# A change to a kernel

A Trainium2 kernel in raw Bass. Each change is traced through the code before it is run; then its result is given, and at the end why.

## The inputs

From the reference program:

~~~python
kernel_name = 'mk_xattn_ffn_d1_seqx_r4_129f37'
~~~

The reference program's inputs, by name, type and shape:

~~~text
x: float32 [4, 512, 512]
ctx_1024: float32 [4, 512, 256]
L0_xattn_Wq: float32 [128, 256]
L0_xattn_bq: float32 [128]
L0_xattn_Wk: float32 [128, 256]
L0_xattn_bk: float32 [128]
L0_ffn_gate_cp: float32 [8134]
L0_ffn_up_cp: float32 [8134]
L0_ffn_down_cp: float32 [8134]
~~~

## The kernel

This version passes the check below. Parts that the changes do not touch are left out, as marked.

~~~python
import numpy as np
import concourse.bass as bass
from concourse import mybir
from contextlib import ExitStack
BF16 = mybir.dt.np(mybir.dt.bfloat16)
B, TOK, HID, CTX, DK, INTER = 4, 512, 512, 256, 128, 2048
NCTRL = int(INTER * HID / 128.9)
STEP = (NCTRL - 1) / (INTER * HID - 1)
PERIOD = 1 / STEP
P = 128
NT = HID // P
CLS = 4
MT = INTER // P
G_NODES = 4 * CLS + 1
G_FN = 2 * G_NODES
G_K = 3 * G_FN
# ... lines 17 to 19 left out
D_EDGES = (0, 32, 64, 94, 130, 164, 196, 227, 262, 292, 327, 355, 387, 421, 453, 485, 521, 552, 582, 617, 650, 685,
# ... lines 21 to 23 left out
D_CELLS = len(D_EDGES) - 1
D_NODES = len(D_EDGES)
D_LIVE = 64
# ... lines 27 to 34 stand in the diff
S2, S3 = 256.0, 2048.0
EPS = 1e-5
def hermite(u):
# ... lines 38 to 59 left out
    r2 = x**2 - (value * e**2 + slope * 2 * e * width * STEP)
    r3 = x**3 - (value * e**3 + slope * 3 * e**2 * width * STEP)
# ... lines 62 to 64 left out
    first = PERIOD * (1 - (start - np.floor(start)))
# ... lines 66 to 78 left out
    down = (np.searchsorted(D_EDGES, np.arange(INTER), side="right") - 1) % CLS
# ... lines 80 to 86 left out
def constants():
# ... lines 88 to 92 left out
    part = np.arange(G_K) // G_FN
# ... lines 94 to 98 left out
    jump = {2: np.array([0.5, -1, 0, 1, -0.5]), 3: np.array([0.5, -2, 3, -2, 0.5])}
    pick = np.zeros((2, 2, 2, 32, CLS, 2, P))
    r2, r3 = np.zeros((P, INTER)), np.zeros((P, INTER))
# ... lines 102 to 112 left out
        mid, half = (phase.max() + phase.min()) / 2, (phase.max() - phase.min()) / 2
# ... lines 114 to 137 left out
    basis, spread = np.zeros((P, MT, D_LIVE)), np.zeros((HALF, MT, P))
# ... lines 139 to 144 left out
    r2, r3 = np.zeros((P, MT, CLS, 2, BLK)), np.zeros((P, MT, CLS, 2, BLK))
    for m in range(MT):
# ... lines 147 to 152 left out
        spread[k, m, np.arange(P)] = 0.5 / S2
        both = np.stack(cell_residual(tiles[m][:, None], left[k][:, None], right[k][:, None], place[k]))
        both = both.reshape(2, P, CLS, CLS, BLK)
        r2[:, m], r3[:, m] = both[:, :, :, blocks(w)]
        both[:, :, :, blocks(w)] = 0
        if both.any():
# ... lines 159 to 165 stand in the diff
    f32, f32r, bf16, fp16 = mybir.dt.float32, mybir.dt.float32r, mybir.dt.bfloat16, mybir.dt.float16
    ALU, ACT, AX = mybir.AluOpType, mybir.ActivationFunctionType, mybir.AxisListType
    ctx = ExitStack()
    with ctx:
        def sb(name, shape, dt, stack=ctx):
            return stack.enter_context(nc.sbuf_tensor(name, shape, dt))
        def sem(name):
            return ctx.enter_context(nc.semaphore(name))
        wqk = sb("wqk", [P, 2, CTX // P, DK], f32)
# ... lines 175 to 183 left out
        gu_r = [sb(f"{n}_r", [P, CLS, CLS * P], f32r) for n in ("gate", "up")]
        gu_v = [sb(f"{n}_v", [G_K, MT, P], f32r) for n in ("gate", "up")]
        d_v = sb("d_v", [P, 2, HID], f32r)
        d_u = sb("d_u", [P, MT, 2, P], f32r)
        ctxT = sb("ctxT", [P, CTX // P, TOK], f32)
        qk = sb("qk", [P, 2, TOK], f32)
# ... lines 190 to 199 stand in the diff
        bst1, bst2 = sb("bst1", [P, NT, 6], f32), sb("bst2", [P, NT, 6], f32)
        mv1, mv2 = sb("mv1", [P, NT, 2], f32), sb("mv2", [P, NT, 2], f32)
# ... lines 202 to 210 stand in the diff
        basis_f = sb("basis_f", [P, MT, D_LIVE], f32, prep)
        coef = sb("coef", [2 * WROWS, 2, CLS, G_K], f32, prep)
        prod2 = sb("prod2", [P, 2, 2, HID], f32, prep)
        win = sb("win", [P, INTER], f32, prep)
# ... lines 215 to 229 stand in the diff
        inter = sb("inter", [P, 3, TOK], f32)
        il = sb("il", [P, 2, TOK], f32r)
        zd = sb("zd", [P, 2, TOK], f32r)
# ... lines 233 to 239 stand in the diff
            first, n = 2 * w, 16 if w + 1 < CLS else 15
            row = d_u[:, CLS * w:CLS * (w + 1), part]
            if w + 1 < CLS:
                return row.rearrange("p m (q e) -> p m q e", e=8)[:, :, :, first:first + 4]
            return row[:, :, first:first + 8 * n].rearrange("p m (q e) -> p m q e", e=8)[:, :, :, 0:4]
# ... lines 245 to 247 left out
        def in_tiles(psum):
            return psum[0:G_K, :].rearrange("p (w n) -> p w n", w=CLS)
        bank = [ctx.enter_context(nc.psum_tensor(f"bank{n}", [P, 512], f32)) for n in range(8)]
        gbank, ubank, obank = bank[0:2], bank[2:4], bank[0:4]
        zgbank, zdbank = bank[4], bank[5]
        abank = bank[6:8]
# ... lines 254 to 260 stand in the diff
            stats2 mv2_done ve2_done rstd2_done xn2_done xn2T_mm xn2r_done xn2l_done
            wqk_hi wqk_split basis_hi basis_split ctx_hi ctx_split qkl_done
            x1_kept zg_mm zg_hi zg_done g_mm u_mm silu_done mult_done ih_done il_done zd_mm zd_hi zd_done
            out_mm out_added"""
        s = {n: sem(n) for n in names.split()}
        def first(b):
            return isinstance(b, int) and b == 0
        def attention_only(st):
            st.constants()
            st.qk(0)
            for t in range(2):
                st.softmax(0, t)
                st.energy(0, t)
            for a in range(4):
                st.split_windows(a)
                st.powers(a)
# ... lines 277 to 287 stand in the diff
            st.residual(1)
            for t in range(2):
                st.prob_t(0, t)
            st.spread(3)
            st.residual(2)
# ... lines 293 to 315 left out
            st.residual(6)
            st.add_xm(0, 0)
            st.xm(0, 2)
            for u in range(6, 8):
                st.node_weights(u)
            st.residual(7)
# ... lines 322 to 356 stand in the diff
                st.split_ctx(a)
            st.activate(b, 0)
            st.activate(b, 1)
            st.round_inter(b, 0)
            if a is not None:
                st.qk(a)
# ... lines 363 to 466 left out
            if a is not None:
# ... lines 468 to 470 left out
                st.cast_t(a, 2)
            st.down(b, 3, range(MT))
            if a is not None:
                for t in range(2, 4):
                    st.norm_t(a, t)
                st.cast_t(a, 3)
# ... lines 477 to 483 stand in the diff
        @block.sync
        def _(sp):
            def load(dst, name, signal):
                sp.dma_start(dst, d[name]).then_inc(s[signal], 16)
            def load_window(n, name):
                rows = d[name].rearrange("(r q) n -> r (q n)", q=P // WROWS)
                sp.dma_start(win[WROWS * n:WROWS * (n + 1), :], rows).then_inc(s["win_in"], 16)
            load(wqk[:, 1], "wkT", "wqk_in")
            load(wqk[:, 0], "wqT", "wqk_in")
            sp.dma_start(ctxT[:], d["ctxT"][0]).then_inc(s["ctx_in"], 16)
# ... lines 494 to 501 left out
            load(r2g[:], "g_r2", "r_in")
            load(r3g[:], "g_r3", "r_in")
            load(power[:], "g_power", "power_in")
            load(coef[:].rearrange("p u a n -> p u (a n)"), "g_coef", "coef_in")
            load(g_low[:], "g_low", "coef_in")
            load(ident[:], "ident", "ident_in")
# ... lines 508 to 522 stand in the diff
            def fetch(src, b):
                return d[src][bass.ds(b, 1)].rearrange("a p t n -> (a p) t n")
            def batch(b, more):
                sp.wait_ge(s["xn2_done"], NT * (b + 1))
                sp.wait_ge(s["x1_kept"], b + 1)
                sp.dma_start(x[:], fetch("x", b + 1)).then_inc(s["x_in"], 16)
                sp.wait_ge(s["xn2T_mm"], NT * (b + 1))
                sp.dma_start(xT[:], fetch("xT", b + 1)).then_inc(s["xt_in"], 16)
                if more:
                    sp.wait_ge(s["ctx_split"], b + 1)
                    sp.dma_start(ctxT[:], fetch("ctxT", b + 2)).then_inc(s["ctx_in"], 16)
                for t in range(NT):
                    store(b, t)
            sp.wait_ge(s["qk_mm"], 2)
# ... lines 537 to 544 left out
        def _(act):
            class Stages:
# ... lines 547 to 552 left out
                def qk(b):
                    for n in range(2):
                        act.wait_ge(s["qk_mm"], 2 * b + n + 1)
# ... lines 556 to 558 left out
                        dst = qk if first(b) else qk_h
                        nc.scalar.activation(dst[:, n], abank[n][:], ACT.Identity, bias=bqk[:, n:n + 1]).then_inc(s["qk_done"], 1)
                def split_ctx(b):
                    act.wait_ge(s["ctx_in"], 16 * (b + 1))
                    act.wait_ge(s["xm_mm"], NT * b)
                    nc.scalar.activation(ctx_h, ctxT[:], ACT.Copy).then_inc(s["ctx_hi"], 1)
                def split_weights():
                    act.wait_ge(s["wqk_in"], 2 * 16)
                    nc.scalar.activation(wqk_h[:], wqk[:], ACT.Copy).then_inc(s["wqk_hi"], 1)
# ... lines 568 to 573 stand in the diff
                    pass
                def softmax(b, t):
# ... lines 576 to 581 stand in the diff
                    pass
                def scale(b):
                    pass
                def spread(r):
                    pass
                def residual(r):
                    pass
                def prob_t(b, t):
# ... lines 590 to 595 stand in the diff
                    if not (isinstance(b, int) and b == 0):
                        act.wait_ge(s["u_mm"], MT * b)
                    nc.scalar.activation(xh[:], xT[:], ACT.Copy).then_inc(s["xh_done"], 1)
                def powers(a):
                    pass
                def node_weights(u):
                    n, a = u // CLS, u % CLS
                    act.wait_ge(s["node_mm"], u + 1)
                    nc.scalar.activation(gu_v[n][:, a:MT:CLS], in_tiles(bank[4 + u % 2]), ACT.Copy).then_inc(s["node_hi"], 1)
                def down_nodes():
# ... lines 606 to 616 stand in the diff
                    act.wait_ge(s["du_zero"], 1)
                    for w in range(CLS):
                        nc.scalar.activation(live(0, w), live_basis(w), ACT.Copy).then_inc(s["du_hi"], 1)
                def xm(b, t):
                    pass
                def add_xm(b, t):
                    act.wait_ge(s["xm_mm"], NT * b + t + 1)
# ... lines 624 to 628 left out
                    nc.scalar.activation(xm_[:, t % 2], abank[t % 2][:], ACT.Identity, bias=nmr1[:, t:t + 1],
                                         scale=rstd1[:, t:t + 1]).then_inc(s["xm_scaled"], 1)
                def cast_t(b, t):
                    act.wait_ge(s["xn2T_mm"], NT * b + t + 1)
                    nc.scalar.activation(xn2r[:, t], abank[t % 2][:], ACT.Copy).then_inc(s["xn2r_done"], 1)
                def norm_t(b, t):
                    pass
# ... lines 636 to 642 stand in the diff
                def gate_up(b, m):
                    pass
                def activate(b, m):
                    act.wait_ge(s["g_mm"], MT * b + m + 1)
                    if m >= 3:
                        act.wait_ge(s["il_done"], MT * b + m - 2)
                    nc.scalar.activation(inter[:, m % 3], gbank[m % 2][:], ACT.Silu).then_inc(s["silu_done"], 1)
                def round_inter(b, m):
                    act.wait_ge(s["mult_done"], MT * b + m + 1)
                    nc.scalar.activation(ih[:, m], inter[:, m % 3], ACT.Copy).then_inc(s["ih_done"], 1)
                def down_basis(b, m):
                    pass
                def down_split(b):
                    act.wait_ge(s["zd_mm"], MT * (b + 1))
                    act.wait_ge(s["energy_mm"], NT * (b + 1) if isinstance(b, int) and b == B - 1 else NT * (b + 2))
                    nc.scalar.activation(zd[:, 0], zdbank[:], ACT.Copy).then_inc(s["zd_hi"], 1)
                def down(b, t, tiles):
                    pass
                def down_tail(b, t):
                    pass
# ... lines 663 to 665 left out
        def _(dve):
            V = nc.vector
            class Stages:
# ... lines 669 to 684 left out
                def split_ctx(b):
                    dve.wait_ge(s["ctx_hi"], b)
                    V.tensor_tensor(ctx_l, ctxT[:], ctx_h.bitcast(f32), ALU.subtract).then_inc(s["ctx_split"], 1)
                def split_weights():
                    dve.wait_ge(s["wqk_hi"], 1)
                    V.tensor_tensor(wqk_l[:], wqk[:], wqk_h[:].bitcast(f32), ALU.subtract).then_inc(s["wqk_split"], 1)
# ... lines 691 to 693 left out
                def stats(b):
# ... lines 695 to 700 left out
                    for t in range(NT):
                        last = V.bn_aggr(mv1[:, t], bst1[:, t])
                    last.then_inc(s["mv1_done"], 1)
                def mean_shift(b):
                    dve.wait_ge(s["rstd1_done"], b + 1)
                    V.scalar_tensor_tensor(nmr1[:], mv1[:, :, 0], -1.0, rstd1[:], ALU.mult, ALU.mult).then_inc(s["nmr_done"], 1)
                def energy(b, t):
                    pass
                def softmax(b, t):
                    dve.wait_ge(s["energy_mm"], NT * b + t + 1)
                    V.tensor_reduce(nmax[:, t:t + 1], abank[t % 2][:], AX.X, ALU.max, negate=True).then_inc(s["max_done"], 1)
                def scale(b):
                    dve.wait_ge(s["exp_done"], NT * (b + 1))
                    V.reciprocal(rinv[:], rsum[:]).then_inc(s["rinv_done"], 1)
                    dve.wait_ge(s["rinv_done"], b + 1)
                    for t in range(NT):
                        V.tensor_scalar(prob[:, t], prob[:, t], rinv[:, t:t + 1], None, ALU.mult).then_inc(s["prob_done"], 1)
                def spread(r):
                    pass
                def residual(r):
                    dve.wait_ge(s["res_mm"], r + 1)
                    if r == 0:
# ... lines 723 to 743 stand in the diff
                def node_weights(u):
                    n, a = u // CLS, u % CLS
                    if u == 0:
                        dve.wait_ge(s["coef_in"], 2 * 16)
                    dve.wait_ge(s["node_hi"], u + 1)
                    part = gu_v[n][:, a:MT:CLS]
                    V.scalar_tensor_tensor(part, part.bitcast(f32), g_low[:, 1:2], in_tiles(bank[4 + u % 2]), ALU.mult, ALU.add).then_inc(s["node_done"], 1)
                def down_nodes():
                    dve.wait_ge(s["dtap_mul"], 4)
                    V.tensor_tensor(d_coef[:, 0:2], d_coef[:, 0:2], d_coef[:, 2:4], ALU.add).then_inc(s["dtap_sum"], 1)
                    dve.wait_ge(s["dtap_sum"], 1)
                    V.tensor_tensor(d_coef[:, 0], d_coef[:, 0], d_coef[:, 1], ALU.add).then_inc(s["dtap_sum"], 1)
# ... lines 756 to 762 left out
                    V.scalar_tensor_tensor(ja, jb, 2.0, ja, ALU.mult, ALU.add).then_inc(s["jump_d"], 1)
                    V.scalar_tensor_tensor(knots[:, 0], knots[:, 1], -4.0, knots[:, 0], ALU.mult, ALU.add).then_inc(s["jump_c"], 1)
# ... lines 765 to 767 left out
                    V.scalar_tensor_tensor(jb, knots[:, 0], S2 / S3, knots[:, 2], ALU.mult, ALU.add).then_inc(s["jump_d"], 1)
                    for k in range(2):
                        dve.wait_ge(s["jump_hi"], k + 1)
                        V.tensor_tensor(jump[k][HALF:P], (ja, jb)[k][HALF:P], jump[k][HALF:P], ALU.subtract).then_inc(s["jump_split"], 1)
# ... lines 772 to 774 left out
                        V.tensor_tensor(live(1, w), live_basis(w), live(0, w).bitcast(f32), ALU.subtract).then_inc(s["du_done"], 1)
                def xm(b, t):
                    pass
# ... lines 778 to 789 left out
                def cast_t(b, t):
                    dve.wait_ge(s["xn2r_done"], NT * b + t + 1)
                    V.tensor_tensor(xn2l[:, t], abank[t % 2][:], xn2r[:, t].bitcast(f32), ALU.subtract).then_inc(s["xn2l_done"], 1)
                def norm_t(b, t):
                    pass
                def project(b):
                    dve.wait_ge(s["zg_hi"], b + 1)
                    V.scalar_tensor_tensor(zg[:], zg[:].bitcast(f32), g_low[:, 0:1], zgbank[0:G_K, :], ALU.mult, ALU.add).then_inc(s["zg_done"], 1)
                def gate_up(b, m):
                    pass
                def activate(b, m):
                    dve.wait_ge(s["silu_done"], MT * b + m + 1)
                    dve.wait_ge(s["u_mm"], MT * b + m + 1)
                    V.tensor_tensor(inter[:, m % 3], inter[:, m % 3], ubank[m % 2][:], ALU.mult).then_inc(s["mult_done"], 1)
                def round_inter(b, m):
                    pass
                def down_basis(b, m):
                    pass
                def down_split(b):
                    dve.wait_ge(s["zd_hi"], b + 1)
                    V.tensor_tensor(zd[:, 1], zdbank[:], zd[:, 0].bitcast(f32), ALU.subtract).then_inc(s["zd_done"], 1)
                def down(b, t, tiles):
                    pass
                def down_tail(b, t):
                    dve.wait_ge(s["out_mm"], NT * b + t + 1)
                    dve.wait_ge(s["x1_kept"], b + 1)
                    V.tensor_tensor(xres[:, t], xres[:, t], obank[t][:], ALU.add).then_inc(s["out_added"], 1)
# ... lines 817 to 822 left out
        def _(pool):
            G = nc.gpsimd
            class Stages:
# ... lines 826 to 829 left out
                def qk(b):
                    pass
                def split_ctx(b):
                    pass
                def split_weights():
                    pass
                def split_basis():
                    pass
                def stats(b):
                    pool.wait_ge(s["consts_set"], 1)
                    pool.wait_ge(s["mv1_done"], b + 1)
                    G.tensor_tensor(ve1[:], mv1[:, :, 1], eps[:], ALU.add).then_inc(s["ve1_done"], 1)
                    pool.wait_ge(s["ve1_done"], b + 1)
                    G.tensor_tensor(rstd1[:], ve1[:], neghalf[:], ALU.pow).then_inc(s["rstd1_done"], 1)
                def energy(b, t):
                    pass
                def softmax(b, t):
                    pass
                def mean_shift(b):
                    pass
                def scale(b):
                    pass
                def spread(r):
# ... lines 853 to 867 stand in the diff
                    pass
                def split_x(b):
                    pass
                def powers(a):
# ... lines 872 to 874 left out
                    c = slice(a * HID, (a + 1) * HID)
                    G.tensor_tensor(power[:, c], power[:, c], win[0:2 * WROWS, c], ALU.mult).then_inc(s["power_done"], 1)
                def node_weights(u):
                    pass
                def down_nodes():
                    pool.wait_ge(s["dnode_in"], 32)
# ... lines 881 to 887 stand in the diff
                    G.tensor_tensor(jb, knots[:, 3], knots[:, 1], ALU.subtract).then_inc(s["jump_sums"], 1)
                    pool.wait_ge(s["jump_sums"], 2)
                    G.tensor_tensor(knots[:, 0], knots[:, 0], knots[:, 4], ALU.add).then_inc(s["jump_sums"], 1)
                    G.tensor_tensor(knots[:, 1], knots[:, 1], knots[:, 3], ALU.add).then_inc(s["jump_sums"], 1)
# ... lines 892 to 895 left out
                def xm(b, t):
                    pass
                def add_xm(b, t):
                    pool.wait_ge(s["mv2_done"], NT * b + t + 1)
                    G.tensor_tensor(ve2[:, t:t + 1], mv2[:, t, 1:2], eps[:, t:t + 1], ALU.add).then_inc(s["ve2_done"], 1)
                    pool.wait_ge(s["ve2_done"], NT * b + t + 1)
                    G.tensor_tensor(rstd2[:, t:t + 1], ve2[:, t:t + 1], neghalf[:, t:t + 1], ALU.pow).then_inc(s["rstd2_done"], 1)
                def cast_t(b, t):
                    pass
# ... lines 905 to 911 stand in the diff
                    pool.wait_ge(s["out_stored"], 16 * NT * b + 1)
                    G.tensor_tensor(xres[:], x[:], ones[:].broadcast_to([P, NT, HID]), ALU.mult).then_inc(s["x1_kept"], 1)
                def gate_up(b, m):
                    pass
                def activate(b, m):
                    pass
                def round_inter(b, m):
                    pool.wait_ge(s["ih_done"], MT * b + m + 1)
                    if m >= 2:
                        pool.wait_ge(s["zd_mm"], MT * b + m - 1)
                    G.tensor_tensor(il[:, m % 2], inter[:, m % 3], ih[:, m].bitcast(f32), ALU.subtract).then_inc(s["il_done"], 1)
                def down_basis(b, m):
                    pass
                def down_split(b):
                    pass
                def down(b, t, tiles):
                    pass
                def down_tail(b, t):
                    pass
            program(pool, Stages)
        @block.tensor
        def _(pe):
            mm = nc.tensor.matmul
            class Stages:
# ... lines 936 to 956 left out
                def split_ctx(b):
                    pass
                def split_weights():
                    pass
                def split_basis():
                    pass
                def stats(b):
                    pass
                def energy(b, t):
# ... lines 966 to 973 left out
                    if first(b):
                        last = mm(abank[t % 2][:], qk_[:, 0, c], qk_[:, 1], start=True, stop=True)
                    else:
                        mm(abank[t % 2][:], qk_h[:, 0, c], qk_h[:, 1], start=True, stop=False)
                        mm(abank[t % 2][:], qk_l[:, 0, c], qk_h[:, 1], start=False, stop=False)
                        last = mm(abank[t % 2][:], qk_h[:, 0, c], qk_l[:, 1], start=False, stop=True)
                    last.then_inc(s["energy_mm"], 1)
                def softmax(b, t):
                    pass
                def mean_shift(b):
                    pass
                def scale(b):
                    pass
                def residual(r):
                    pass
                def spread(r):
                    if r >= 2:
                        pe.wait_ge(s["res_mul"], 2 * (r - 1))
                    if r < CLS:
# ... lines 993 to 1010 stand in the diff
                        pe.wait_ge(s["prob_done"], NT * (b + 1))
                    if t >= 2:
                        pe.wait_ge(s["pl_done"], NT * b + t - 1)
                    for m in range(NT):
                        last = nc.tensor.transpose(abank[t % 2][:, m * P:(m + 1) * P], prob[:, m, t * P:(t + 1) * P], ident[:])
                    last.then_inc(s["pT_mm"], 1)
                def split_prob(b, t):
                    pass
                def split_x(b):
                    pass
# ... lines 1021 to 1050 left out
                def add_xm(b, t):
                    pass
                def norm_t(b, t):
# ... lines 1054 to 1058 left out
                    for l in range(NT):
                        last = nc.tensor.transpose(abank[t % 2][:, l * P:(l + 1) * P], xn2[:, l, t * P:(t + 1) * P], ident[:])
                    last.then_inc(s["xn2T_mm"], 1)
                def cast_t(b, t):
                    pass
                def project(b):
# ... lines 1065 to 1067 left out
                    for a in range(CLS):
                        pe.wait_ge(s["xn2l_done"], NT * b + a + 1)
                        mm(zgbank[0:G_K, :], g_basis_h[:, a], xn2r[:, a], start=a == 0, stop=False)
                        mm(zgbank[0:G_K, :], g_basis_l[:, a], xn2r[:, a], start=False, stop=False)
                        last = mm(zgbank[0:G_K, :], g_basis_h[:, a], xn2l[:, a], start=False, stop=a == CLS - 1)
                    last.then_inc(s["zg_mm"], 1)
                def gate_up(b, m):
                    w, a = m // CLS, m % CLS
# ... lines 1076 to 1082 stand in the diff
                        if m >= 2:
                            pe.wait_ge(s[read], MT * b + m - 1)
                        mm(dst[m % 2][:], gu_r[n][:, a, w * P:(w + 1) * P], xn2r[:, a], start=True, stop=False)
                    for n, (dst, done) in enumerate(((gbank, "g_mm"), (ubank, "u_mm"))):
                        mm(dst[m % 2][:], gu_v[n][:, m], zg[:], start=False, stop=True).then_inc(s[done], 1)
                def activate(b, m):
                    pass
                def round_inter(b, m):
                    pass
                def down_basis(b, m):
                    if m == 0:
                        pe.wait_ge(s["zd_done"], b)
                    pe.wait_ge(s["ih_done"], MT * b + m + 1)
                    mm(zdbank[:], d_u[:, m, 0], ih[:, m], start=m == 0, stop=False)
                    mm(zdbank[:], d_u[:, m, 1], ih[:, m], start=False, stop=False)
                    pe.wait_ge(s["il_done"], MT * b + m + 1)
                    mm(zdbank[:], d_u[:, m, 0], il[:, m % 2], start=False, stop=m == MT - 1).then_inc(s["zd_mm"], 1)
                def down_split(b):
                    pass
                def down(b, t, tiles):
                    if t == 0:
# ... lines 1104 to 1109 stand in the diff
                        mm(in_blocks(obank[t][:], m // CLS), ih[:, m, t * P:(t + 1) * P], d_r[:, m], start=m == 0, stop=False, skip_group_check=True)
                def down_tail(b, t):
                    if t == 0:
                        pe.wait_ge(s["zd_done"], b + 1)
                    for z, v in ((0, 0), (0, 1), (1, 0)):
                        last = mm(obank[t][:], zd[:, z, t * P:(t + 1) * P], d_v[:, v], start=False, stop=(z, v) == (1, 0), skip_group_check=True)
                    last.then_inc(s["out_mm"], 1)
            qk_, spread_ = qk, spread
            program(pe, Stages)
def kernel(x, ctx_1024, L0_xattn_Wq, L0_xattn_bq, L0_xattn_Wk, L0_xattn_bk, L0_ffn_gate_cp, L0_ffn_up_cp, L0_ffn_down_cp):
# ... lines 1120 to 1122 left out
    x, ctx_1024, wq, bq, wk, bk, gate, up, down = (np.asarray(a) for a in (
# ... lines 1124 to 1141 left out
~~~

## The check

Each version is built for the chip and then run in the instruction-level simulator with its race detector on. The run must end, and the outputs must be finite and agree with the reference within bounds. A version can fail by a data race, a semaphore race, a deadlock, NaN or inf, wrong values, a read of memory that it has not written, or a refusal by the build. The simulator fills memory that was never written with NaN and refuses most reads of bytes that still belong to an earlier tile.

## Change 1, to the kernel above

~~~diff
--- before.py
+++ after.py
@@ -27,8 +27,8 @@
 BLK = P // CLS
 SHIFT = 7
 STRIP = CLS * 2 * BLK
-PAIRS = MT // 2
-RES = 2 * CLS + PAIRS
+GATE_RES = 2 * CLS
+RING = 4
 LAG = 3
 HALF = 64
 WIDTH = PERIOD / 4
@@ -159,7 +159,8 @@
             raise ValueError("a break outside its blocks")
     c["d_basis"] = basis.reshape(P, MT * D_LIVE).astype(np.float32)
     c["d_spread"] = np.tile(spread.reshape(HALF, INTER), (2, 1)).astype(BF16)
-    c["d_r2"], c["d_r3"] = (r.reshape(P, MT * STRIP).astype(np.float16) for r in (r2, r3))
+    both = np.stack([r.reshape(P, MT, STRIP) for r in (r2, r3)], 2).astype(np.float16)
+    c["d_r"] = both.reshape(P, MT * 2 * STRIP)
     c["ident"] = np.eye(P, dtype=np.float32)
     return c, at, hidden, tiles
 def xattn_spline_ffn_kernel(nc: bass.Bass, d, out: bass.AP):
@@ -190,10 +191,15 @@
         x = sb("x", [P, NT, HID], f32)
         xT = sb("xT", [P, NT, TOK], f32)
         xh = sb("xh", [P, NT, TOK], f32r)
+        later = ExitStack()
+        prod_d = sb("prod_d", [P, RING, 2, STRIP], f32, later)
+        rd_b, rd_a = (sb(f"rd_{n}", [P, MT // 2, 2, STRIP], fp16, later) for n in "ba")
+        later.close()
         xl = sb("xl", [P, NT, TOK], f32r)
         prob = sb("prob", [P, NT, TOK], f32)
         ph = sb("ph", [P, NT, TOK], f32r)
         pl = sb("pl", [P, NT, TOK], f32r)
+        spread = sb("spread", [P, MT, P], bf16)
         nmax = sb("nmax", [P, NT], f32)
         rsum = sb("rsum", [P, NT], f32)
         rinv = sb("rinv", [P, NT], f32)
@@ -202,9 +208,9 @@
         ve1, ve2 = sb("ve1", [P, NT], f32), sb("ve2", [P, NT], f32)
         rstd1, rstd2 = sb("rstd1", [P, NT], f32), sb("rstd2", [P, NT], f32)
         nmr1 = sb("nmr1", [P, NT], f32)
-        xn2, xn2r, xn2l, xm = xT, xh, pl, qk
+        xn2, xn2r, xn2l, xm = xT, xh, xl, qk
         g_basis = qk[:].rearrange("p a n -> p (a n)")[:, 0:CLS * G_K].rearrange("p (a n) -> p a n", a=CLS)
-        ctx_h, ctx_l = xl[:, 0:2], xl[:, 2:4]
+        ctx_h, ctx_l = pl[:, 0:2], pl[:, 2:4]
         prep = ExitStack()
         power = sb("power", [2 * WROWS, INTER], f32, prep)
         pick = sb("pick", [P, 2, CLS, 2, P], bf16, prep)
@@ -215,15 +221,9 @@
         win_h, win_hl = (sb(n, [P, INTER], bf16, prep) for n in ("win_h", "win_hl"))
         r2g, r3g = (sb(n, [P, INTER], fp16, prep) for n in ("r2g", "r3g"))
         knots = sb("knots", [P, 5, HID], f32, prep)
-        spread = sb("spread", [P, MT, P], bf16, prep)
         d_coef = sb("d_coef", [P, 4, HID], f32, prep)
         d_pt = sb("d_pt", [P, 4, HID], f32, prep)
         prep.close()
-        again = ExitStack()
-        sb("pad2", [P, MT * STRIP + 2 * CLS * G_K + 4 * HID + INTER], f32, again)
-        rd3 = sb("rd3", [P, MT * STRIP], fp16, again)
-        rd2 = sb("rd2", [P, MT * STRIP], fp16, again)
-        again.close()
         d_r = sb("d_r", [P, MT, STRIP], f32r)
         ih = sb("ih", [P, MT, TOK], f32r)
         xres = sb("xres", [P, NT, HID], f32)
@@ -233,7 +233,7 @@
         zg = sb("zg", [G_K, TOK], f32r)
         qk_h, qk_l = sb("qk_h", [P, 2, TOK], f32r), zd
         ja, jb = (win[:, n * HID:(n + 1) * HID] for n in range(2))
-        jump = [knots[:, 3 + n, 0:HID // 2].bitcast(bf16) for n in range(2)]
+        jump = [wqk[:, n].rearrange("p c n -> p (c n)").bitcast(bf16) for n in range(2)]
         def in_blocks(row, w):
             return row.rearrange("p (g r l) -> p g r l", g=CLS, r=CLS)[:, :, blocks(w)]
         def live(part, w):
@@ -254,7 +254,7 @@
         names = """wqk_in bqk_in ident_in basis_in ctx_in x_in xt_in win_in pick_in power_in coef_in r_in rd_in dnode_in dbasis_in
             knot_in out_stored
             consts_set du_zero win_hi win_split power_done node_mm node_hi node_done
-            jump_sums jump_k2 jump_c jump_d jump_hi jump_split res_mm res_mul res_done
+            jump_sums jump_k2 jump_c jump_d jump_hi jump_split res_mm res_mul res_done dres_mm dres_mul dres_done spread_in rda_in rdb_in
             dtap_mul dtap_sum dv_hi dv_done du_hi du_done
             qk_mm qk_done energy_mm max_done exp_done rinv_done prob_done pT_mm ph_done pl_done
             stats1 mv1_done ve1_done rstd1_done nmr_done xh_done xsplit_done xm_mm xm_scaled x1_added
@@ -277,11 +277,12 @@
             for t in range(2, 4):
                 st.energy(0, t)
                 st.softmax(0, t)
-            for r in range(2):
-                st.spread(r)
+            st.spread(0)
+            st.spread(1)
             st.residual(0)
             st.scale(0)
             st.split_basis()
+            st.split_weights()
             for u in range(2):
                 st.node_weights(u)
             st.spread(2)
@@ -322,35 +323,145 @@
             st.add_xm(0, 1)
             st.xm(0, 3)
             st.jumps()
-            for r in range(8, 10):
-                st.spread(r)
             st.add_xm(0, 2)
             st.add_xm(0, 3)
             st.down_factors()
-            st.split_weights()
             st.cast_t(0, 0)
             st.norm_t(0, 0)
-            st.residual(8)
-            st.spread(10)
             st.cast_t(0, 1)
             st.norm_t(0, 1)
-            st.residual(9)
-            st.spread(11)
-            st.residual(10)
-            st.spread(12)
             st.cast_t(0, 2)
             st.norm_t(0, 2)
-            st.residual(11)
-            st.spread(13)
-            st.residual(12)
-            st.spread(14)
             st.cast_t(0, 3)
             st.norm_t(0, 3)
             st.down_nodes()
-            st.residual(13)
-            st.spread(15)
-            for r in range(14, 16):
-                st.residual(r)
+        def ffn_first(st, b, a):
+            st.project(b)
+            for m in range(MT):
+                st.down_spread(m)
+                st.down_residual(m)
+            if True:
+                st.split_ctx(a)
+            st.activate(b, 0)
+            st.activate(b, 1)
+            st.round_inter(b, 0)
+            if True:
+                st.qk(a)
+            st.gate_up(b, 0)
+            st.activate(b, 2)
+            st.round_inter(b, 1)
+            for m in range(1, 3):
+                st.gate_up(b, m)
+            st.activate(b, 3)
+            st.round_inter(b, 2)
+            st.gate_up(b, 3)
+            st.activate(b, 4)
+            st.round_inter(b, 3)
+            st.down_basis(b, 0)
+            st.gate_up(b, 4)
+            st.down_basis(b, 1)
+            st.activate(b, 5)
+            st.round_inter(b, 4)
+            st.gate_up(b, 5)
+            st.activate(b, 6)
+            st.round_inter(b, 5)
+            st.down_basis(b, 2)
+            st.activate(b, 7)
+            st.round_inter(b, 6)
+            st.gate_up(b, 6)
+            st.down_basis(b, 3)
+            st.gate_up(b, 7)
+            st.down_basis(b, 4)
+            st.gate_up(b, 8)
+            st.down_basis(b, 5)
+            st.activate(b, 8)
+            st.round_inter(b, 7)
+            st.activate(b, 9)
+            st.round_inter(b, 8)
+            st.gate_up(b, 9)
+            st.activate(b, 10)
+            st.round_inter(b, 9)
+            st.down_basis(b, 6)
+            st.gate_up(b, 10)
+            st.down_basis(b, 7)
+            st.gate_up(b, 11)
+            st.down_basis(b, 8)
+            st.activate(b, 11)
+            st.round_inter(b, 10)
+            st.activate(b, 12)
+            st.round_inter(b, 11)
+            st.gate_up(b, 12)
+            st.activate(b, 13)
+            st.round_inter(b, 12)
+            st.activate(b, 14)
+            st.round_inter(b, 13)
+            st.down_basis(b, 9)
+            st.gate_up(b, 13)
+            st.down_basis(b, 10)
+            st.gate_up(b, 14)
+            st.down_basis(b, 11)
+            st.gate_up(b, 15)
+            st.activate(b, 15)
+            st.round_inter(b, 14)
+            st.round_inter(b, 15)
+            st.down_basis(b, 12)
+            if True:
+                st.split_x(a)
+                st.softmax(a, 0)
+                st.energy(a, 0)
+            st.down_basis(b, 13)
+            if True:
+                st.softmax(a, 1)
+                st.energy(a, 1)
+            st.down(b, 0, range(MT - LAG))
+            for m in range(14, 16):
+                st.down_basis(b, m)
+            if True:
+                st.energy(a, 2)
+            st.down_split(b)
+            if True:
+                st.energy(a, 3)
+                st.softmax(a, 2)
+            st.down(b, 0, range(MT - LAG, MT))
+            if True:
+                st.softmax(a, 3)
+            st.down(b, 1, range(MT))
+            if True:
+                st.scale(a)
+                st.split_prob(a, 0)
+                for t in range(2):
+                    st.prob_t(a, t)
+                st.split_prob(a, 1)
+            for t in range(2):
+                st.down_tail(b, t)
+            if True:
+                st.prob_t(a, 2)
+                st.split_prob(a, 2)
+                st.prob_t(a, 3)
+                st.split_prob(a, 3)
+                for t in range(3):
+                    st.xm(a, t)
+                st.stats(a)
+                st.mean_shift(a)
+                for t in range(2):
+                    st.add_xm(a, t)
+                st.xm(a, 3)
+                for t in range(2, 4):
+                    st.add_xm(a, t)
+                st.cast_t(a, 0)
+            st.down(b, 2, range(MT))
+            st.down_tail(b, 2)
+            if True:
+                st.cast_t(a, 1)
+                for t in range(2):
+                    st.norm_t(a, t)
+                st.cast_t(a, 2)
+            st.down(b, 3, range(MT))
+            if True:
+                for t in range(2, 4):
+                    st.norm_t(a, t)
+                st.cast_t(a, 3)
+            st.down_tail(b, 3)
         def ffn(st, b, a=None):
             st.project(b)
             if a is not None:
@@ -477,7 +588,8 @@
             st.down_tail(b, 3)
         def program(eng, st):
             attention_only(st)
-            with eng.Fori(0, B - 1) as b:
+            ffn_first(st, 0, 1)
+            with eng.Fori(1, B - 1) as b:
                 ffn(st, b, b + 1)
             ffn(st, B - 1)
         block = ctx.enter_context(nc.Block())
@@ -508,15 +620,17 @@
             sp.dma_start(xT[:], d["xT"][0]).then_inc(s["xt_in"], 16)
             sp.dma_start(x[:], d["x"][0]).then_inc(s["x_in"], 16)
             load(knots[:].rearrange("p w n -> p (w n)"), "d_knot", "knot_in")
-            load(spread[:].rearrange("p m n -> p (m n)"), "d_spread", "knot_in")
+            load(spread[:].rearrange("p m n -> p (m n)"), "d_spread", "spread_in")
             load(basis_f[:].rearrange("p m n -> p (m n)"), "d_basis", "dbasis_in")
             load(d_coef[:].rearrange("p k n -> p (k n)"), "d_coef", "dnode_in")
             load(d_pt[:].rearrange("p k n -> p (k n)"), "d_node", "dnode_in")
             sp.wait_ge(s["energy_mm"], NT)
             load(g_basis.rearrange("p a n -> p (a n)"), "g_basis", "basis_in")
-            sp.wait_ge(s["res_mul"], 4 * CLS)
-            load(rd2[:], "d_r2", "rd_in")
-            load(rd3[:], "d_r3", "rd_in")
+            half = d["d_r"].rearrange("p (h n) -> h p n", h=2)
+            sp.wait_ge(s["xm_mm"], NT)
+            sp.dma_start(rd_a[:].rearrange("p m k n -> p (m k n)"), half[0]).then_inc(s["rda_in"], 16)
+            sp.wait_ge(s["pT_mm"], NT)
+            sp.dma_start(rd_b[:].rearrange("p m k n -> p (m k n)"), half[1]).then_inc(s["rdb_in"], 16)
             def store(b, t):
                 sp.wait_ge(s["out_added"], NT * b + t + 1)
                 sp.dma_start(out[bass.ds(b, 1), t].rearrange("a p n -> (a p) n"), xres[:, t]).then_inc(s["out_stored"], 16)
@@ -568,6 +682,10 @@
                 def split_basis():
                     act.wait_ge(s["basis_in"], 16)
                     nc.scalar.activation(g_basis_h[:], g_basis, ACT.Copy).then_inc(s["basis_hi"], 1)
+                def down_spread(m):
+                    pass
+                def down_residual(m):
+                    pass
                 def stats(b):
                     pass
                 def energy(b, t):
@@ -576,6 +694,7 @@
                     act.wait_ge(s["max_done"], NT * b + t + 1)
                     if t == 0 and not (isinstance(b, int) and b == 0):
                         act.wait_ge(s["pT_mm"], NT * b)
+                        act.wait_ge(s["dres_mul"], MT)
                     nc.scalar.activation(prob[:, t], abank[t % 2][:], ACT.Exp, bias=nmax[:, t:t + 1],
                                          accum_out=rsum[:, t:t + 1]).then_inc(s["exp_done"], 1)
                 def mean_shift(b):
@@ -590,6 +709,8 @@
                     pass
                 def split_prob(b, t):
                     act.wait_ge(s["pT_mm"], NT * b + t + 1)
+                    if t == 0 and not first(b):
+                        act.wait_ge(s["dres_mul"], MT)
                     nc.scalar.activation(ph[:, t], abank[t % 2][:], ACT.Copy).then_inc(s["ph_done"], 1)
                 def split_x(b):
                     act.wait_ge(s["xt_in"], 16 * (b + 1))
@@ -606,11 +727,13 @@
                     act.wait_ge(s["dtap_sum"], 2)
                     nc.scalar.activation(d_v[:, 0], d_coef[:, 0], ACT.Copy).then_inc(s["dv_hi"], 1)
                 def jump_inputs():
-                    act.wait_ge(s["knot_in"], 32)
+                    act.wait_ge(s["knot_in"], 16)
                     nc.scalar.activation(knots[:, 2], knots[:, 2], ACT.Copy, scale=0.75).then_inc(s["jump_k2"], 1)
                 def jumps():
                     for k in range(2):
                         act.wait_ge(s["jump_d"], k + 1)
+                        act.wait_ge(s["wqk_split"], 1)
+                        act.wait_ge(s["qk_mm"], 2)
                         nc.scalar.activation(jump[k], (ja, jb)[k], ACT.Copy).then_inc(s["jump_hi"], 1)
                 def down_factors():
                     act.wait_ge(s["dbasis_in"], 16)
@@ -636,7 +759,7 @@
                 def project(b):
                     act.wait_ge(s["zg_mm"], b + 1)
                     if isinstance(b, int) and b == 0 or not isinstance(b, int):
-                        act.wait_ge(s["res_done"], RES)
+                        act.wait_ge(s["res_done"], GATE_RES)
                         act.wait_ge(s["du_done"], CLS)
                         act.wait_ge(s["dv_done"], 1)
                     nc.scalar.activation(zg[:], zgbank[0:G_K, :], ACT.Copy).then_inc(s["zg_hi"], 1)
@@ -723,21 +846,34 @@
                         dve.wait_ge(s["r_in"], 32)
                     if r >= 2:
                         dve.wait_ge(s["res_done"], r - 1)
-                    if r == 2 * CLS:
-                        dve.wait_ge(s["rd_in"], 32)
-                    n = r % CLS if r < 2 * CLS else r - 2 * CLS
-                    for k, part in enumerate((r2g, r3g) if r < 2 * CLS else (rd2, rd3)):
+                    n = r % CLS
+                    for k, part in enumerate((r2g, r3g)):
                         V.tensor_tensor(prod2[:, r % 2, k], bank[2 * (r % 2) + k][:], part[:, n * HID:(n + 1) * HID], ALU.mult).then_inc(s["res_mul"], 1)
+                def down_spread(m):
+                    pass
+                def down_residual(m):
+                    dve.wait_ge(s["dres_mm"], m + 1)
+                    dve.wait_ge(s[("rda_in", "rdb_in")[m // (MT // 2)]], 16)
+                    if m == 0:
+                        dve.wait_ge(s["zg_mm"], 1)
+                    if m >= RING:
+                        dve.wait_ge(s["dres_done"], m - RING + 1)
+                    part = (rd_a, rd_b)[m // (MT // 2)][:, m % (MT // 2)].rearrange("p k n -> p (k n)")
+                    V.tensor_tensor(prod_d[:, m % RING].rearrange("p k n -> p (k n)"), zgbank[:], part, ALU.mult).then_inc(s["dres_mul"], 1)
                 def prob_t(b, t):
                     pass
                 def split_prob(b, t):
                     dve.wait_ge(s["ph_done"], NT * b + t + 1)
                     if t == 0 and not first(b):
-                        dve.wait_ge(s["zg_mm"], b)
+                        dve.wait_ge(s["qk_mm"], 2 * b + 2)
                     V.tensor_tensor(pl[:, t], abank[t % 2][:], ph[:, t].bitcast(f32), ALU.subtract).then_inc(s["pl_done"], 1)
                 def split_x(b):
                     dve.wait_ge(s["xh_done"], b + 1)
-                    dve.wait_ge(s["qk_mm"], 2 * b + 2)
+                    if first(b):
+                        pass
+                    else:
+                        dve.wait_ge(s["zg_mm"], b)
+                        dve.wait_ge(s["dres_done"], MT)
                     V.tensor_tensor(xl[:], xT[:], xh[:].bitcast(f32), ALU.subtract).then_inc(s["xsplit_done"], 1)
                 def powers(a):
                     pass
@@ -853,15 +989,17 @@
                     pass
                 def residual(r):
                     pool.wait_ge(s["res_mul"], 2 * r + 2)
-                    if r < 2 * CLS:
-                        dst = gu_r[r // CLS][:, r % CLS]
-                    else:
-                        if r == 2 * CLS:
-                            pool.wait_ge(s["node_mm"], 2 * CLS)
-                        if r == 2 * CLS + 6:
-                            pool.wait_ge(s["du_done"], CLS)
-                        dst = d_r[:, 2 * (r - 2 * CLS):2 * (r - 2 * CLS) + 2].rearrange("p m n -> p (m n)")
+                    dst = gu_r[r // CLS][:, r % CLS]
                     G.tensor_tensor(dst, prod2[:, r % 2, 0], prod2[:, r % 2, 1], ALU.add).then_inc(s["res_done"], 1)
+                def down_spread(m):
+                    pass
+                def down_residual(m):
+                    pool.wait_ge(s["dres_mul"], m + 1)
+                    if m == 0:
+                        pool.wait_ge(s["node_mm"], 2 * CLS)
+                        pool.wait_ge(s["res_mm"], GATE_RES)
+                        pool.wait_ge(s["du_done"], CLS)
+                    G.tensor_tensor(d_r[:, m], prod_d[:, m % RING, 0], prod_d[:, m % RING, 1], ALU.add).then_inc(s["dres_done"], 1)
                 def prob_t(b, t):
                     pass
                 def split_prob(b, t):
@@ -881,7 +1019,7 @@
                     for k in range(4):
                         G.tensor_tensor(d_coef[:, k], d_coef[:, k], d_pt[:, k], ALU.mult).then_inc(s["dtap_mul"], 1)
                 def jump_inputs():
-                    pool.wait_ge(s["knot_in"], 32)
+                    pool.wait_ge(s["knot_in"], 16)
                     pool.wait_ge(s["win_split"], CLS)
                     pool.wait_ge(s["power_done"], CLS)
                     G.tensor_tensor(ja, knots[:, 0], knots[:, 4], ALU.subtract).then_inc(s["jump_sums"], 1)
@@ -905,7 +1043,8 @@
                 def norm_t(b, t):
                     pass
                 def project(b):
-                    pool.wait_ge(s["res_done"], RES)
+                    pool.wait_ge(s["res_done"], GATE_RES)
+                    pool.wait_ge(s["jump_split"], 2)
                     pool.wait_ge(s["du_done"], CLS)
                     pool.wait_ge(s["dv_done"], 1)
                     pool.wait_ge(s["x1_added"], NT * (b + 1))
@@ -993,18 +1132,21 @@
                         pe.wait_ge(s["win_split"], r + 1)
                     if r == 0:
                         pe.wait_ge(s["pick_in"], 16)
-                    if r == 2 * CLS:
+                    c = slice(r % CLS * HID, (r % CLS + 1) * HID)
+                    for k in range(2):
+                        last = mm(bank[2 * (r % 2) + k][:], pick[:, r // CLS, r % CLS, k], win_hl[:, c], start=True, stop=True)
+                    last.then_inc(s["res_mm"], 1)
+                def down_spread(m):
+                    if m == 0:
+                        pe.wait_ge(s["zg_done"], 1)
+                        pe.wait_ge(s["spread_in"], 16)
                         pe.wait_ge(s["jump_split"], 2)
+                    pe.wait_ge(s["dres_mul"], m)
                     for k in range(2):
-                        dst = bank[2 * (r % 2) + k]
-                        if r < 2 * CLS:
-                            c = slice(r % CLS * HID, (r % CLS + 1) * HID)
-                            last = mm(dst[:], pick[:, r // CLS, r % CLS, k], win_hl[:, c], start=True, stop=True)
-                        else:
-                            for n in range(2):
-                                m = 2 * (r - 2 * CLS) + n
-                                last = mm(dst[:, n * STRIP:(n + 1) * STRIP], spread_[:, m], in_blocks(jump[k], m // CLS), start=True, stop=True)
-                    last.then_inc(s["res_mm"], 1)
+                        last = mm(zgbank[:, k * STRIP:(k + 1) * STRIP], spread_[:, m], in_blocks(jump[k], m // CLS), start=True, stop=True)
+                    last.then_inc(s["dres_mm"], 1)
+                def down_residual(m):
+                    pass
                 def prob_t(b, t):
                     if t == 0:
                         pe.wait_ge(s["ident_in"], 16)
@@ -1076,7 +1218,7 @@
                     if m == 0:
                         pe.wait_ge(s["zg_done"], b + 1)
                         pe.wait_ge(s["xn2r_done"], NT * (b + 1))
-                        pe.wait_ge(s["res_done"], RES)
+                        pe.wait_ge(s["res_done"], GATE_RES)
                         pe.wait_ge(s["du_done"], CLS)
                         pe.wait_ge(s["dv_done"], 1)
                     for n, (dst, read) in enumerate(((gbank, "silu_done"), (ubank, "mult_done"))):
@@ -1104,6 +1246,7 @@
                         if tiles[0] == 0:
                             pe.wait_ge(s["silu_done"], MT * b + MT - 1)
                         pe.wait_ge(s["ih_done"], MT * b + tiles[-1] + 1)
+                        pe.wait_ge(s["dres_done"], MT)
                     if t == 1:
                         pe.wait_ge(s["mult_done"], MT * (b + 1))
                     for m in tiles:
~~~

### Trace

1. The diff in order.
   - Constants: `GATE_RES` = 8, `RING` = 4. `d_r2`/`d_r3` become one `d_r` of [P, MT·2·STRIP].
   - Allocation: `prod_d`, `rd_b`, `rd_a` on a `later` stack that closes before `xl`. `spread` becomes permanent; `xn2l` moves from `pl` to `xl`; `ctx_h`/`ctx_l` move from `xl` to `pl`; the `again` stack goes; `jump` moves from `knots` to `wqk`.
   - Semaphores: `dres_mm`, `dres_mul`, `dres_done`, `spread_in`, `rda_in`, `rdb_in`.
   - Program: residuals 8 to 15 are replaced by `down_spread`/`down_residual` in a peeled `ffn_first`; `split_weights` moves earlier; the loop becomes `Fori(1, B - 1)`.
   - Sync: a separate `spread_in`, and two half loads of `d_r`.
   - Engines: new stages and waits on ACT, DVE, Pool and PE.

2. Overlay bytes per partition. `prod_d` is 4·2·256·4 = 8192; `rd_b` and `rd_a` are 8·2·256·2 = 8192 each. After the close, `xl`, `prob` and `ph` are 4·512·4 = 8192 each. So `prod_d` = `xl`, `rd_b` = `prob`, `rd_a` = `ph`, exactly. `pl` and `spread` lie beyond.

3. Does the space grow? `spread` adds 4096 permanent bytes. Prep without it is power 8192 + pick 4096 + basis_f 4096 + coef 3264 + prod2 8192 + win 8192 + win_h/hl 8192 + r2g/r3g 8192 + knots 10240 + d_coef 8192 + d_pt 8192 = 79040. The tensors allocated over prep, from `d_r` to `qk_h`, are 16384 + 32768 + 8192 + 6144 + 4096 + 4096 + 2048 + 4096 = 77824. The peak was 83136 (prep with `spread`); it is now 4096 + 79040 = 83136. No change.

4. Is `ph` free when `rd_a` lands? Sync waits `s["xm_mm"], NT`, so the four xm products that consume `ph` and `pl` are done. The DVE read of `ph` produced `pl`, which those products consume; the wait lines in `xm` are left out. `rd_b` waits `s["pT_mm"], NT`, the last transposes of `prob`. Both closed.

5. Can batch 1 overwrite these loads early? ACT `softmax(1, 0)` now has `act.wait_ge(s["dres_mul"], MT)` before writing `prob`, and `split_prob(1, 0)` has it before `ph`. At 16, DVE has read all of `rd_a` and `rd_b`. Later t are behind t = 0 on the strict-FIFO ACT queue. Closed.

6. `prod_d` over `xl`. Its first writer is `down_residual(0)`, after `dve.wait_ge(s["zg_mm"], 1)`: project(0) has finished reading `xn2l` = `xl`. The ring: m=0..3 use slots 0..3; m=4 waits `dres_done` ≥ 1, the Pool read of slot 0; m=15 waits ≥ 12, slot 3's read by m=11. `split_x(1)` writes `xl` after `zg_mm` ≥ 1 and `dres_done` ≥ 16. For a later a, `zg_mm` ≥ a means project(a−1) is complete. Ordered.

7. Could `cast_t` write `xn2l` into `xl` while xm still reads `xl`? DVE waits `xn2r_done`, which ACT posts after `xn2T_mm`. The transposes of `norm_t` stand behind `xm(0,3)` on PE. The Trainium skill's TensorE page states that MATMULs start and complete in program order, and a transpose is one. `ffn_first` also has xm(a,3) before norm_t. Ordered.

8. `ctx_h`/`ctx_l` in `pl`. ACT waits `xm_mm` ≥ NT·b, so for b=1 all four batch-0 products are done with `pl`. DVE follows `ctx_hi`. `split_prob(1,0)` writes `pl` only after `qk_mm` ≥ 4, the reads of ctx. Since `xn2l` left `pl`, dropping `zg_mm` there loses nothing.

9. `jump` in `wqk`: each n is 256 f32 = 512 bf16 = HID, so the shape agrees. Other readers are the ACT cast and DVE subtract (`wqk_split` ≥ 1 covers both) and PE qk(0) (`qk_mm` ≥ 2). The new waits name both. `split_weights` precedes `jumps` in the program, so they can be met. Where `wqk_h`/`wqk_l` live is left out; no printed line aliases them.

10. `d_r` over prep spans bytes 0 to 16384: power, pick and basis_f exactly. Pool's first `down_residual` waits `node_mm` 8, `res_mm` 8 and `du_done` 4, one per occupant.
    `ih` spans 16384 to 49152, over coef, prod2, win, win_h/hl and most of r2g/r3g. Its first write follows `mult_done`, hence `u_mm(0)`, hence PE, which passed `jump_split` ≥ 2 and `res_done` ≥ 8.
    `xres` (49152 to 57344) overlaps r3g and knots. Pool's project gained `s["jump_split"], 2`, which ends the jump arithmetic on knots and win.
    `inter`, `il`, `zd`, `zg`, `qk_h` overlay the knots tail, d_coef and d_pt. ACT's `dv_done` wait, and `g_mm` for knots, order those.

11. zgbank. `down_spread(0)` waits `zg_done` 1, after both ACT and DVE reads of bank 4. Two products fill columns 0:256 and 256:512, each start and stop, so the second's bit clear harms no open sum. DVE reads after `dres_mm` ≥ m+1; PE waits `dres_mul` ≥ m before overwriting: m=1 waits 1, m=15 waits 15. The last read ends before `dres_done` 16, which PE's `down(0,0)` waits for, ahead of project(1). No collision.

12. Operands. DVE takes one PSUM tensor, an fp16 SBUF tensor and an f32 SBUF output: legal. Pool reads only SBUF. `d_r` is stacked (P, MT, 2, STRIP), matching [m, k, n] in `rd_a`/`rd_b` and the column halves of the bank. `half[0]` holds m=0..7, `half[1]` m=8..15. All four engine classes define both new stages.

13. Loads. `knot_in` now has one DMA and its waits are 16. `spread_in`, `rda_in` and `rdb_in` have one DMA each and are waited at 16. `rd_in` has no waiter left. No ambiguous count.

14. Deadlock? DVE at m=4 needs Pool's first sum; Pool's project needs attention signals. Its `out_stored` ≥ 1 at b=0 is unchanged; the matching increment is in left-out text. Sync needs `xm_mm` 4, produced without `rd_a`. In `ffn_first`, activate m needs il(m−3), which needs basis(m−5). Before gate_up 6, PE has basis 0 to 2, with ih2 and il2 available from gates 0 to 5; before gate_up 8, basis 4 needs only gate 4 and basis 2. `down_split` waits `energy_mm` 8; energy(1,3) needs only softmax t=1, already issued. After that, `Fori(1, 3)` runs b = 1, 2, then b = 3: the batch count is right.

15. All traced places close. The riskiest new access is `rd_b`/`rd_a` under live `prob`/`ph`, closed by `xm_mm`/`pT_mm` before the loads and by `dres_mul` ≥ MT before reuse. Left-out lines leave some residual risk. The forecast is a pass.

Verdict before the run: it passes the check (chance of passing: 84 in 100).

### Result

The version passed the check.

## Why change 1 passed

A near version failed with a semaphore race:

~~~text
SemaphoreRace: DVE (I-858) waits for semaphore $112 rd_in >= 16, which can be met by SP (I-79) (incremented it to 16) and also by SP (I-81) (incremented it to 32): on hardware the wait may pass after either.
~~~

From that version to this one:

~~~diff
--- before.py
+++ after.py
@@ -255,5 +255,5 @@
             knot_in out_stored
             consts_set du_zero win_hi win_split power_done node_mm node_hi node_done
-            jump_sums jump_k2 jump_c jump_d jump_hi jump_split res_mm res_mul res_done dres_mm dres_mul dres_done spread_in
+            jump_sums jump_k2 jump_c jump_d jump_hi jump_split res_mm res_mul res_done dres_mm dres_mul dres_done spread_in rda_in rdb_in
             dtap_mul dtap_sum dv_hi dv_done du_hi du_done
             qk_mm qk_done energy_mm max_done exp_done rinv_done prob_done pT_mm ph_done pl_done
@@ -629,7 +629,7 @@
             half = d["d_r"].rearrange("p (h n) -> h p n", h=2)
             sp.wait_ge(s["xm_mm"], NT)
-            sp.dma_start(rd_a[:].rearrange("p m k n -> p (m k n)"), half[0]).then_inc(s["rd_in"], 16)
+            sp.dma_start(rd_a[:].rearrange("p m k n -> p (m k n)"), half[0]).then_inc(s["rda_in"], 16)
             sp.wait_ge(s["pT_mm"], NT)
-            sp.dma_start(rd_b[:].rearrange("p m k n -> p (m k n)"), half[1]).then_inc(s["rd_in"], 16)
+            sp.dma_start(rd_b[:].rearrange("p m k n -> p (m k n)"), half[1]).then_inc(s["rdb_in"], 16)
             def store(b, t):
                 sp.wait_ge(s["out_added"], NT * b + t + 1)
@@ -854,5 +854,5 @@
                 def down_residual(m):
                     dve.wait_ge(s["dres_mm"], m + 1)
-                    dve.wait_ge(s["rd_in"], 16 + 16 * (m >= MT // 2))
+                    dve.wait_ge(s[("rda_in", "rdb_in")[m // (MT // 2)]], 16)
                     if m == 0:
                         dve.wait_ge(s["zg_mm"], 1)
~~~

The easiest place to break was the split load of `d_r`. Sync sends `half[0]` into `rd_a` and `half[1]` into `rd_b`. Between the two it waits only `s["pT_mm"], NT`, on PE work, so nothing makes the second DMA wait for the first to land.

The near version counted both on `rd_in`, and DVE waited `16 + 16 * (m >= MT // 2)`. For m = 0 to 7 that is 16. The message says the wait for 16 on `rd_in` can be met by SP (I-79) and also by SP (I-81). The only increments of `rd_in` that are printed for that version are the two half loads, and the only printed waits for 16 on it are DVE's for m = 0 to 7.

The deciding rule is the checker's, in the message: one wait must not be satisfiable by different increments. The Trainium skill's DMA page gives the hardware ground: each of up to 16 SDMA engines adds its own +1, so completions of two DMAs in flight can fill one count. DVE could then read `rd_a` before it has landed.

Here `s[("rda_in", "rdb_in")[m // (MT // 2)]], 16` has one DMA behind each name, so 16 means that half has landed.

The reused bytes hold too: `xm_mm` and `pT_mm` precede the loads over `ph` and `prob`, and `dres_mul` ≥ 16 precedes the next writes there.

The trace in hindsight. The forecast was right. Step 13 decided it: `rda_in` and `rdb_in` have "one DMA each" and are waited at 16, which is exactly where the near version failed. Steps 4 and 5 close the overlay that step 15 calls riskiest; step 6 closes that of `prod_d` over `xl`.

One detail of step 14 is false: basis 4 does not need "only gate 4 and basis 2". On ACT `round_inter(b, 4)` stands after `activate(b, 5)`, which waits for gate 5; PE issues gate 5 before basis 4, so the step's conclusion stands. The recount gives 79040 bytes for prep, 77824 for the tensors over it and 83136 for both peaks.

Step 4 rested partly on left-out `xm` waits, step 9 on where `wqk_h` lies, and step 14 on the `out_stored` increment and the opening lines of `energy`. The pass settles those for the simulator; it settles nothing about the chip.

To carry over. When one load is split into two DMAs that may be in flight together, check that a wait for the first half alone has a semaphore the second half cannot raise. When their destinations overlay older buffers, check the waits on both the old readers and the next writers.
